# A change to a kernel

A Trainium2 kernel in raw Bass. Each change is traced through the code before it is run; then its result is given, and at the end why.

## The inputs

From the reference program:

~~~python
kernel_name = 'mk_flamingo_gated_d2_seqx_r8_1c8099'
~~~

The reference program's inputs, by name, type and shape:

~~~text
x: float32 [8, 128, 128]
ctx_1024: float32 [8, 128, 128]
mask_BxS2_bf0: bool [8, 128]
g_xattn: float32 [2]
g_ffn: float32 [2]
L0_xattn_Wq: float32 [128, 1024]
L0_xattn_Wk: float32 [128, 1024]
L0_xattn_Wv: float32 [128, 1024]
L0_xattn_Wo: float32 [1024, 128]
L0_xattn_bo: float32 [128]
L0_ffn_gate_w: float32 [12, 128]
L0_ffn_expert_bias: float32 [12]
L0_ffn_w1: float32 [8, 256, 128]
L0_ffn_w2: float32 [8, 128, 256]
L1_xattn_Wq: float32 [128, 128]
L1_xattn_bq: float32 [128]
L1_xattn_Wk: float32 [128, 128]
L1_xattn_bk: float32 [128]
L1_xattn_Wv: float32 [128, 128]
L1_xattn_bv: float32 [128]
L1_xattn_Wo: float32 [128, 128]
L1_xattn_bo: float32 [128]
L1_ffn_router_w: float32 [128, 8]
L1_ffn_router_b: float32 [8]
L1_ffn_routed_w1: float32 [8, 128, 64]
L1_ffn_routed_w3: float32 [8, 128, 64]
L1_ffn_routed_w2: float32 [8, 64, 128]
L1_ffn_shared_w1: float32 [2, 128, 64]
L1_ffn_shared_w3: float32 [2, 128, 64]
L1_ffn_shared_w2: float32 [2, 64, 128]
~~~

## The kernel

This version passes the check below. Parts that the changes do not touch are left out, as marked.

~~~python
import math
from contextlib import ExitStack
import numpy as np
import concourse.bass as bass
from concourse import mybir
F32 = mybir.dt.float32
F32R = mybir.dt.float32r
BF16 = mybir.dt.bfloat16
U8 = mybir.dt.uint8
ALU = mybir.AluOpType
ACT = mybir.ActivationFunctionType
X = mybir.AxisListType.X
P = 128
B = 8
T = B * P
HALF = T // 2
HB = B // 2
H4 = 4
G = 4
DH0 = 64
SCALE0 = DH0 ** -0.5
DH1 = 8
SCALE1 = DH1 ** -0.5
E0, E0F = 12, 8
E1, E1S = 8, 10
F1 = 64
C1 = E1S * F1 // P
STEPS = 2 * G
UNITS = 2 * STEPS
N0 = 2 * E0F
N1 = 2 * C1
MASKED = -float(2 ** 100)
EPS = 1e-5
def pair1(n):
    return (n % C1 - 1) % C1
def ring_order():
    uses = [("k", 0, 0), ("k", 0, 1), ("t", 0, 0), ("v", 0, 0), ("q", 0, 0), ("q", 0, 1), ("v", 0, 1)]
    for u in range(UNITS):
        s = u // 2 + 1
        if s < STEPS:
            uses += ([("k", s, 0), ("q", s, 0), ("k", s, 1)] if u % 2 == 0 else
                     [("q", s, 1), ("v", s, 0), ("v", s, 1)])
        uses += {4: [("t", 0, 1)], 12: [("t", 1, 0)], 13: [("l", 0, 0)], 14: [("k1", 0), ("k1", 1)],
                 15: [("v1", 0), ("v1", 1)]}.get(u, [])
        uses += {8: [("y0", 0, 0)], 9: [("y0", 0, 1)]}.get(u, [])
    for n in range(N0):
        uses += {0: [("y0", 1, 0)], 1: [("y0", 1, 1)], 5: [("t", 1, 1)], 6: [("l", 0, 1)], 10: [("t", 2, 0)],
                 11: [("q1", 0)]}.get(n, [])
    for b in range(B + 1):
        if b < B:
            uses.append(("m", b))
        uses += {0: [("t", 2, 1)], 1: [("q1", 1)], 5: [("y1", 0, 0), ("y1", 0, 1)], 7: [("t", 3, 0)],
                 B: [("l", 1, 0)]}.get(b, [])
        if b:
            uses.append(("o", b - 1))
    uses += [("y1", 1, 0), ("y1", 1, 1), ("g", 0), ("t", 3, 1)]
    for n in range(1, N1):
        if pair1(n) < C1 - 1:
            uses.append(("b", n))
        uses += {2: [("l", 1, 1)], 4: [("g", 1)]}.get(n, [])
    return uses
RING = ring_order()
USE = {name: k for k, name in enumerate(RING)}
AREAS = [("s", 0, 0), ("s", 0, 1)]
for seq in range(B):
    AREAS += [("s", seq + 1, 0), ("s", seq + 1, 1)] if seq + 1 < B else []
    AREAS += [("t", seq, 0), ("t", seq, 1)]
AREA = {name: k for k, name in enumerate(AREAS)}
def build(nc, x, ctxT, mask, g_x, g_f, w0, wo0, bo0, gw0, gb0, f0w1, f0w2,
          wqk1, bqk1, wv1, bv1, wo1, bo1, gw1, gb1, f1w13, f1w2,
          ident, causal, k_rows, zeros, col_sel, pairs, rev0, rev1, out):
    with ExitStack() as ctx:
        def sb(name, shape, dt=F32):
            return ctx.enter_context(nc.sbuf_tensor(name, shape, dt))
        def sem(name):
            return ctx.enter_context(nc.semaphore(name))
# ... lines 77 to 90 left out
        maskb = sb("maskb", [P, B, P], BF16)
        warm_sb = sb("warm_sb", [P, 512], BF16)
        row_of = sb("row_of", [P, 2, 32])
        tanh_g = sb("tanh_g", [P, 4])
# ... lines 95 to 110 left out
        q1s = arena_r[:, 0:4 * T].rearrange("p (i t) -> p i t", i=4)
# ... lines 112 to 119 left out
        PT = sb("PT", [P, 2, H4, P])
# ... lines 121 to 123 left out
        R = sb("R", [P, 2 * P])
# ... lines 125 to 133 left out
        q1_hi = sb("q1_hi", [P, HALF], F32R)
        q1_lo = sb("q1_lo", [P, HALF], F32R)
        v1f = sb("v1f", [P, B, P])
        NM = sb("NM", [P, P])
# ... lines 138 to 153 left out
        f1_hi, f1_lo = f1_r[:, 0], f1_r[:, 1]
        k1_hi, k1_lo = f1_r[:, 0, 0:T], f1_r[:, 1, 0:T]
        f1_w2 = sb("f1_w2", [P, C1, P])
        hid = sb("hid", [P, 2, 2, HALF])
        row_dram = nc.dram_tensor("row_dram", (2, P, T), F32, kind="Internal").ap()
        k_dram = nc.dram_tensor("k_dram", (16, 24, T), F32, kind="Internal").ap()
        q_dram = nc.dram_tensor("q_dram", (2, 16, 24, HALF), F32, kind="Internal").ap()
        SP, TP, OC, MB = (ctx.enter_context(nc.psum_tensor(n, [P, 2, 512], F32)) for n in ("SP", "TP", "OC", "MB"))
        SLOT = [SP, TP, OC]
        def half(h):
            return slice(HALF * h, HALF * (h + 1))
        def seqs(h):
            return slice(HB * h, HB * (h + 1))
        def batch(b):
            return slice(P * b, P * (b + 1))
        def by_seq(ap):
            return ap.rearrange("p (b k) -> p b k", b=HB)
        def nth(n, h):
            return 2 * n + h + 1
        def area(*name):
            return AREA[name] % 3, AREA[name] // 3
        in_x = [sem("in_x0"), sem("in_x1")]
        in_ctx = [sem("in_ctx0"), sem("in_ctx1")]
        in_id, in_mask, in_misc, in_r0, in_f0, in_f0w2, in_wo, in_w1, in_wv1, in_r1, in_f1, in_f1w2 = (
            sem(n) for n in ("in_id", "in_mask", "in_misc", "in_r0", "in_f0", "in_f0w2", "in_wo", "in_w1", "in_wv1",
                             "in_r1", "in_f1", "in_f1w2"))
        in_rows = sem("in_rows")
        in_w0 = [sem("in_w0a"), sem("in_w0b")]
        consts, ctx_hi, ctx_lo, mask_done, tanh_done, bog_done, bqk_done = (
            sem(n) for n in ("consts", "ctx_hi", "ctx_lo", "mask_done", "tanh_done", "bog_done", "bqk_done"))
        w_first = sem("w_first")
        w_hi, w_lo, f0_his, f0_los, f1_his, f1_los, w1_his, w1_los = (
            sem(n) for n in ("w_hi", "w_lo", "f0_his", "f0_los", "f1_his", "f1_los", "w1_his", "w1_los"))
        full = [sem("full0"), sem("full1")]
        logit_in = sem("logit_in")
        q_ready, k_ready, v_ready = sem("q_ready"), sem("k_ready"), sem("v_ready")
        scores, masked, maxed, shifted, turned, expd, o_full, o_sum, o_done = (
            sem(n) for n in ("scores", "masked", "maxed", "shifted", "turned", "expd", "o_full", "o_sum", "o_done"))
        stat, rstds, normed_, hi_, lo_, flat_, biased, res = (
            sem(n) for n in ("stat", "rstd", "xn", "xhi", "xlo", "xflat", "biased", "res"))
        diff, ediff, gated = ([sem(f"{n}{i}") for i in range(2)] for n in ("diff", "ediff", "gated"))
        h_full, hid_done, y_full, added = (sem(n) for n in ("h_full", "hid_done", "y_full", "added"))
        k1_his, k1_los, v1_done, v1_clear, v1_pad, k_moved = (
            sem(n) for n in ("k1_his", "k1_los", "v1_done", "v1_clear", "v1_pad", "k_moved"))
        warm_set = sem("warm_set")
        row_made, row_sent, row_moved = sem("row_made"), sem("row_sent"), sem("row_moved")
        k_sent, q_sent = sem("k_sent"), [sem("q_sent0"), sem("q_sent1")]
        q1_his, q1_los = sem("q1_his"), sem("q1_los")
        q_moved = [sem("q_moved0"), sem("q_moved1")]
        slot_full = [sem(f"slot_full{i}") for i in range(3)]
        maxed1, shifted1, expd1, o_sum1, o_done1 = (
            sem(n) for n in ("maxed1", "shifted1", "expd1", "o_sum1", "o_done1"))
        gate_hi, gate_lo, pairs_done, in_pairs = sem("gate_hi"), sem("gate_lo"), sem("pairs_done"), sem("in_pairs")
        h1_full, silu1, up1, y1_full = (sem(n) for n in ("h1_full", "silu1", "up1", "y1_full"))
        fin, stored = sem("fin"), sem("stored")
        order = {e: [sem(f"{e}_order"), 0] for e in ("dve", "pool")}
        def link(eng, name, ins):
            c = order[name]
            c[1] += 1
            ins.then_inc(c[0], 1)
            eng.wait_ge(c[0], c[1])
        def ring(name):
            return MB[:, USE[name] % 2, :]
        def wait_full(eng, name):
            eng.wait_ge(full[USE[name] % 2], USE[name] // 2 + 1)
        def ring_read(kind, a, b=0):
            return {"k": (k_ready, 2 * a + b + 1), "q": (q_ready, 2 * a + b + 1), "v": (v_ready, 2 * a + b + 1),
                    "t": (flat_, nth(a // 2, b)) if a % 2 else (lo_, nth(a, b)), "l": (logit_in, nth(a, b)),
                    "y0": (res, 2 * a + b + 1), "y1": (res, 4 + 2 * a + b + 1),
                    "k1": (k1_los, a + 1), "v1": (v1_done, a + 1), "q1": (q1_los, a + 1),
                    "m": (shifted1, a + 1), "o": (o_done1, a + 1), "g": (gate_lo, a + 1),
                    "b": (up1, 2 * a + 2)}[kind]
        def area_read(kind, b, j):
            return (maxed1 if kind == "s" else expd1), 2 * b + j + 1
        block = ctx.enter_context(nc.Block())
        @block.sync
        def _(sp):
            def spread(dst, src, n, s):
                sp.dma_start(dst, src.rearrange("(a t) -> a t", a=1).to_broadcast([P, n])).then_inc(s, 16)
            xt = x.rearrange("b t d -> t b d")
            sp.dma_start(x_sb[:, seqs(0), :], xt[:, seqs(0), :]).then_inc(in_x[0], 16)
# ... lines 235 to 238 left out
            sp.dma_start(x_sb[:, seqs(1), :], xt[:, seqs(1), :]).then_inc(in_x[1], 16)
            sp.dma_start(ctx_f[:, half(1)], ctxT[:, half(1)]).then_inc(in_ctx[1], 16)
            sp.dma_start(w0_raw[:, 1], w0[1]).then_inc(in_w0[1], 16)
            sp.dma_start(k_rows_sb[:], k_rows).then_inc(in_rows, 16)
# ... lines 243 to 245 left out
            spread(bo_sb[:, 1], bo1, P, in_misc)
            for g in range(2, G):
                sp.wait_ge(*((w_first, 2) if g == 2 else (w_lo, 2)))
                sp.dma_start(w0_raw[:, g % 2], w0[g]).then_inc(in_w0[g % 2], 16)
            sp.dma_start(wo_sb[:], wo0.rearrange("c p n -> p c n")).then_inc(in_wo, 16)
            sp.dma_start(gw_sb[0][:], gw0).then_inc(in_r0, 16)
            spread(gb_sb[0][:], gb0, E0, in_r0)
            spread(rev_sb[0][:], rev0, E0, in_r0)
            sp.dma_start(ew_raw[:].rearrange("p (e n) -> p e n", e=E0F), f0w1.rearrange("e p n -> p e n")
                         ).then_inc(in_f0, 16)
            sp.dma_start(f0_w2[:].rearrange("p e c n -> p e (c n)"), f0w2.rearrange("e p n -> p e n")
                         ).then_inc(in_f0w2, 16)
            sp.dma_start(w1_raw[:], wqk1).then_inc(in_w1, 16)
            sp.dma_start(bqk_raw[:], bqk1).then_inc(in_w1, 16)
            sp.dma_start(wv1_sb[:], wv1).then_inc(in_wv1, 16)
            spread(bv1_sb[:], bv1, P, in_wv1)
            sp.dma_start(wo1_sb[:], wo1).then_inc(in_wv1, 16)
            spread(col_sel_sb[:].rearrange("p i n -> p (i n)"), col_sel, 4 * P, in_wv1)
            sp.dma_start(gw_sb[1][:], gw1).then_inc(in_r1, 16)
            spread(gb_sb[1][:], gb1, E1, in_r1)
            spread(rev_sb[1][:], rev1, E1, in_r1)
            def split_heads(dram, hi, lo, parts, sent):
                for c in range(3):
                    sp.dma_start(dram[:, DH1 * c:DH1 * (c + 1), :], (hi, lo)[parts[c]].bitcast(F32)).then_inc(sent, 16)
                sp.wait_ge(sent, 48)
            def place_heads(dst, dram, tok, moved):
                for j in range(4):
                    sp.dma_start(dst[32 * j:32 * j + 24, :, tok].bitcast(F32),
                                 dram.rearrange("(j i) r t -> j r i t", j=4)[j]).then_inc(moved, 16)
            sp.wait_ge(row_made, 2)
            for n in range(2):
                sp.dma_start(row_dram[n], f1_r[:, n, 0:T].bitcast(F32)).then_inc(row_sent, 16)
            sp.wait_ge(row_sent, 32)
            wait_full(sp, ("v", STEPS - 1, 1))
            for n, dst in enumerate((k1s, q1s)):
                for j in range(4):
                    sp.dma_start(dst[32 * j + 24:32 * j + 32].bitcast(F32),
                                 row_dram[n].rearrange("(j i r) t -> j r i t", j=4, i=4)[j]).then_inc(row_moved, 16)
            sp.wait_ge(scores, UNITS)
            spread(v1pad.rearrange("p b i n -> p (b i n)"), zeros, 4 * T, v1_clear)
            sp.wait_ge(k1_los, 2)
            split_heads(k_dram, k1_hi, k1_lo, (0, 1, 0), k_sent)
            place_heads(k1s, k_dram, slice(0, T), k_moved)
            sp.wait_ge(f0_los, 4)
            sp.dma_start(ew_raw[:, 0:2 * P * C1].rearrange("p (e n) -> p e n", e=C1), f1w13.rearrange("e p n -> p e n")
                         ).then_inc(in_f1, 16)
            sp.wait_ge(v1_done, 2)
            sp.dma_start(pair_raw, pairs).then_inc(in_pairs, 16)
            sp.dma_start(f1_w2[:], f1w2.rearrange("e p n -> p e n")).then_inc(in_f1w2, 16)
            for h in range(2):
                sp.wait_ge(q1_los, h + 1)
                split_heads(q_dram[h], q1_hi[:], q1_lo[:], (0, 0, 1), q_sent[h])
                place_heads(q1s, q_dram[h], half(h), q_moved[h])
            ot = out.rearrange("b t d -> t b d")
            for k in range(4):
                sp.wait_ge(fin, k + 1)
                sp.dma_start(ot[:, 2 * k:2 * k + 2, :], xn[:, 2 * k:2 * k + 2, :]).then_inc(stored, 16)
            sp.wait_ge(stored, 64)
        @block.gpsimd
        def _(pool):
            g = nc.gpsimd
            def const(dst, value):
                g.memset(dst, value).then_inc(consts, 1)
            def rstd_of(n, h):
                pool.wait_ge(stat, nth(n, h))
                if n == h == 0:
                    pool.wait_ge(consts, 1)
                link(pool, "pool", g.tensor_scalar(var_eps[:, seqs(h)], mv[:, seqs(h), 1], EPS, None, ALU.add))
                g.tensor_tensor(rstd[:, seqs(h)], var_eps[:, seqs(h)], neg_half[:, seqs(h)], ALU.pow
                                ).then_inc(rstds, 1)
            def split_w0(gr, part):
                sl = slice(0, 512) if part == 0 else slice(512, 768)
                pool.wait_ge(w_hi, 2 * gr + part + 1)
                g.tensor_tensor(w0_lo[:, gr, sl], w0_raw[:, gr % 2, sl], w0_hi[:, gr, sl].bitcast(F32), ALU.subtract
                                ).then_inc(w_lo, 1)
            def split_f0(piece):
                sl = slice(512 * piece, 512 * (piece + 1))
                pool.wait_ge(f0_his, piece + 1)
                g.tensor_tensor(f0_lo[:, sl], ew_raw[:, sl], f0_hi[:, sl].bitcast(F32), ALU.subtract
                                ).then_inc(f0_los, 1)
            def split_f1(piece):
                sl = slice(320 * piece, 320 * (piece + 1))
                pool.wait_ge(f1_his, piece + 1)
                g.tensor_tensor(f1_lo[:, sl], ew_raw[:, sl], f1_hi[:, sl].bitcast(F32), ALU.subtract
                                ).then_inc(f1_los, 1)
            def add_bias(n, h):
                pool.wait_ge(normed_, HB * nth(n, h))
                pool.wait_ge(bog_done, 2)
                g.tensor_tensor(x_sb[:, seqs(h), :], x_sb[:, seqs(h), :],
                                bog[:, n // 2].unsqueeze(1).to_broadcast([P, HB, P]), ALU.add).then_inc(biased, 1)
            def shift(u, b):
                pool.wait_ge(maxed, 2 * u + b + 1)
                g.tensor_tensor(S_sb[:, b], S_sb[:, b], nmax[:, b].unsqueeze(2).to_broadcast([P, H4, P]), ALU.add
                                ).then_inc(shifted, 1)
            def best_difference(n, h):
                pool.wait_ge(diff[n], h + 1)
                g.tensor_tensor(rs[:, 3, :], euler[:], rs[:, 2, :], ALU.pow).then_inc(ediff[n], 1)
            g.memset(warm_sb[:], 0.0).then_inc(warm_set, 1)
            const(neg_half[:], -0.5)
            g.memset(k1_lo.bitcast(F32), 0.0).then_inc(row_made, 1)
            rstd_of(0, 0)
            const(euler[:], math.e)
# ... lines 348 to 378 left out
        def _(act):
            sc = nc.scalar
            def split_ctx(h):
                act.wait_ge(in_ctx[h], 16)
                sc.activation(ctxT_hi[:, half(h)], ctx_f[:, half(h)], ACT.Copy).then_inc(ctx_hi, 1)
            def split_w0(gr, part):
                sl = slice(0, 512) if part == 0 else slice(512, 768)
                act.wait_ge(in_w0[gr % 2], 16 * (gr // 2 + 1))
                sc.activation(w0_hi[:, gr, sl], w0_raw[:, gr % 2, sl], ACT.Copy).then_inc(w_hi, 1)
            def split_f0(piece):
                sl = slice(512 * piece, 512 * (piece + 1))
                act.wait_ge(in_f0, 16)
                sc.activation(f0_hi[:, sl], ew_raw[:, sl], ACT.Copy).then_inc(f0_his, 1)
            def split_f1(piece):
                sl = slice(320 * piece, 320 * (piece + 1))
                act.wait_ge(in_f1, 16)
                if piece == 0:
                    act.wait_ge(k_sent, 48)
                sc.activation(f1_hi[:, sl], ew_raw[:, sl], ACT.Copy).then_inc(f1_his, 1)
            def split_w1(j):
                sl = slice(P * j, P * (j + 1))
                act.wait_ge(in_w1, 32)
                sc.activation(w1_hi[:, sl], w1_raw[:, sl], ACT.Copy, scale=SCALE1 if j == 0 else 1.0
                              ).then_inc(w1_his, 1)
            def xnT_hi_copy(n, h):
                name = ("t", n, h)
                wait_full(act, name)
                sc.activation(xnT_hi[:, half(h)], ring(name), ACT.Copy).then_inc(hi_, 1)
            def queries0(s, p):
                name = ("q", s, p)
                wait_full(act, name)
                if s > 1:
                    act.wait_ge(scores, 2 * (s - 1))
                ins = sc.activation(qT[:, s % 2, p, :], ring(name), ACT.Copy, scale=SCALE0)
                ins.then_inc(q_ready, 1)
            def keys0(s, p):
                name = ("k", s, p)
                wait_full(act, name)
                if s > 1:
                    act.wait_ge(scores, 2 * (s - 1))
                ins = sc.activation(kT[:, s % 2, p, :], ring(name), ACT.Copy)
                ins.then_inc(k_ready, 1)
            def values0(s, w):
                name = ("v", s, w)
                wait_full(act, name)
                if s > 1:
                    act.wait_ge(o_full, 2 * (s - 1))
                ins = sc.activation(v0[:, s % 2, 2 * w:2 * w + 2, :], ring(name).rearrange("p (b n) -> p b n", b=2),
                                    ACT.Copy)
                ins.then_inc(v_ready, 1)
            def exp0(u, b):
                act.wait_ge(turned, 2 * u + b + 1)
                if u:
                    act.wait_ge(o_full, u)
                sc.activation(PT[:, b], TP[:, b, :].rearrange("p (h q) -> p h q", h=H4), ACT.Exp).then_inc(expd, 1)
            def keys1(h):
                name = ("k1", h)
                wait_full(act, name)
                act.wait_ge(bqk_done, 1)
                act.wait_ge(row_sent, 32)
                sc.activation(k1_hi[:, half(h)], ring(name), ACT.Identity, bias=bqk[:, 1:2]).then_inc(k1_his, 1)
            def key_rows():
                act.wait_ge(in_rows, 16)
                act.wait_ge(row_made, 1)
                sc.activation(k1_hi, k1_lo.bitcast(F32), ACT.Identity, bias=k_rows_sb[:, 0:1]).then_inc(row_made, 1)
            def queries1(h):
                name = ("q1", h)
                wait_full(act, name)
                if h:
                    act.wait_ge(q_sent[0], 48)
                sc.activation(q1_hi[:], ring(name), ACT.Identity, bias=bqk[:, 0:1]).then_inc(q1_his, 1)
            def values1(h, i):
                act.wait_ge(v1_done, h + 1)
                act.wait_ge(v1_clear, 16)
                heads = slice(HB * h, HB * (h + 1)), slice(None), slice(DH1 * i, DH1 * (i + 1))
                sc.activation(v1pad[:, :, i].rearrange("p b (j d) -> p b j d", j=4)[:, *heads],
                              v1f[:].rearrange("p b (j d) -> p b j d", j=4)[:, *heads], ACT.Copy).then_inc(v1_pad, 1)
            def silu0(n, c):
                act.wait_ge(h_full, 2 * n + c + 1)
                if n > 1:
                    act.wait_ge(y_full, n - 1)
                bank = (SP, TP)[n % 2]
                sc.activation(hid[:, n % 2, c, :], bank[:, c, :], ACT.Silu).then_inc(hid_done, 1)
# ... lines 462 to 471 left out
            def silu_1(n):
                act.wait_ge(h1_full, n + 1)
                if n > 1:
                    act.wait_ge(up1, 2 * (n - 1))
                bank = (OC, SP)[n % 2]
                sc.activation(hid[:, n % 2, 0, :], bank[:, 0, :], ACT.Silu).then_inc(silu1, 1)
            def gates_hi(h):
                name = ("g", h)
                wait_full(act, name)
                if h:
                    act.wait_ge(up1, 2 * C1)
                else:
                    act.wait_ge(q_sent[1], 48)
                sc.activation(gateT_hi, ring(name)[0:E1, :], ACT.Copy).then_inc(gate_hi, 1)
            def pair_rows():
                act.wait_ge(in_pairs, 16)
                sc.activation(pair_sel, pair_raw, ACT.Copy).then_inc(pairs_done, 1)
            act.dma_start(ctx_f[:, half(0)], ctxT[:, half(0)]).then_inc(in_ctx[0], 16)
            split_w0(0, 0)
            split_ctx(0)
# ... lines 492 to 546 left out
        def _(dve):
            v = nc.vector
            def statistics(n, h):
                if n == 0:
                    dve.wait_ge(in_x[h], 16)
                for b in range(HB * h, HB * (h + 1)):
                    ins = v.bn_stats(stats[:, b, :], x_sb[:, b, :])
                link(dve, "dve", ins)
                for b in range(HB * h, HB * (h + 1)):
                    ins = v.bn_aggr(mv[:, b, :], stats[:, b, :])
                ins.then_inc(stat, 1)
            def normed(n, h):
                dve.wait_ge(rstds, nth(n, h))
                dve.wait_ge(stat, nth(n, h))
                for b in range(HB * h, HB * (h + 1)):
                    v.scalar_tensor_tensor(xn[:, b, :], x_sb[:, b, :], mv[:, b, 0:1], rstd[:, b:b + 1].to_broadcast([P, P]),
                                           ALU.subtract, ALU.mult).then_inc(normed_, 1)
            def xnT_lo_copy(n, h):
                name = ("t", n, h)
                dve.wait_ge(hi_, nth(n, h))
                ins = v.tensor_tensor(xnT_lo[:, half(h)], ring(name), xnT_hi[:, half(h)].bitcast(F32), ALU.subtract)
                ins.then_inc(lo_, 1)
                if n % 2:
                    v.tensor_copy(xnT[:], ring(name)).then_inc(flat_, 1)
            def split_ctx(h):
                dve.wait_ge(ctx_hi, h + 1)
                v.tensor_tensor(ctxT_lo[:, half(h)], ctx_f[:, half(h)], ctxT_hi[:, half(h)].bitcast(F32), ALU.subtract
                                ).then_inc(ctx_lo, 1)
            def split_w0(part):
                sl = slice(0, 512) if part == 0 else slice(512, 768)
                dve.wait_ge(w_hi, part + 1)
                v.tensor_tensor(w0_lo[:, 0, sl], w0_raw[:, 0, sl], w0_hi[:, 0, sl].bitcast(F32), ALU.subtract
                                ).then_inc(w_first, 1)
            def make_mask(h):
                dve.wait_ge(in_mask, 32)
                v.scalar_tensor_tensor(maskb[:, seqs(h), :], by_seq(mask_u8[:, half(h)]), MASKED,
                                       causal_sb[:].unsqueeze(1).to_broadcast([P, HB, P]), ALU.mult, ALU.min
                                       ).then_inc(mask_done, 1)
            def output_bias():
                dve.wait_ge(tanh_done, 1)
                for n in range(2):
                    v.tensor_scalar(bog[:, n], bo_sb[:, n], tanh_g[:, n:n + 1], None, ALU.mult).then_inc(bog_done, 1)
# ... lines 589 to 598 left out
            def tile_max(u, b):
                dve.wait_ge(masked, 2 * u + b + 1)
                if u:
                    dve.wait_ge(shifted, 2 * (u - 1) + b + 1)
                v.tensor_reduce(nmax[:, b], S_sb[:, b], X, ALU.max, negate=True).then_inc(maxed, 1)
            def normalise(u):
                g, w = u // 2 % G, u % 2
# ... lines 606 to 620 left out
            def residual(n, h, w):
                name = ("y0" if n == 0 else "y1", h, w)
                b = HB * h + 2 * w
                wait_full(dve, name)
                dve.wait_ge(biased, nth(n, h))
                ins = v.scalar_tensor_tensor(x_sb[:, b:b + 2, :], ring(name)[:, 0:2 * P].rearrange("p (b d) -> p b d", b=2),
                                             tanh_g[:, n:n + 1], x_sb[:, b:b + 2, :], ALU.mult, ALU.add)
                ins.then_inc(res, 1)
            def stats_after(n, h):
                dve.wait_ge(res, 2 * nth(n // 2, h))
                statistics(n, h)
            def route_best(n, h, parts=(0, 1)):
# ... lines 633 to 636 left out
                L = logit[:, :, 0:ne]
                def first_best(src, best, onehot):
                    link(dve, "dve", v.tensor_reduce(rs[:, best, :], src, X, ALU.max))
                    link(dve, "dve", v.tensor_tensor(t_(2), src, wide(rs[:, best, :]), ALU.is_equal))
                    link(dve, "dve", v.tensor_tensor(t_(2), t_(2), over(rev_sb[n]), ALU.mult))
                    link(dve, "dve", v.tensor_reduce(rs[:, 7, :], t_(2), X, ALU.max))
                    link(dve, "dve", v.tensor_tensor(t_(onehot), t_(2), wide(rs[:, 7, :]), ALU.is_equal))
# ... lines 644 to 656 left out
            def route_gates(n, h):
# ... lines 658 to 669 left out
                if n == 1 and h == 1:
                    wait_full(dve, ("g", 0))
                v.tensor_tensor(dst, t_(4), t_(5), ALU.add).then_inc(gated[n], 1)
                if n == 0:
                    dve.wait_ge(gated[0], h + 1)
# ... lines 675 to 679 left out
            def expert0(n):
                h, e = n // E0F, n % E0F
                dve.wait_ge(y_full, n + 1)
                if n:
                    dve.wait_ge(added, n)
                for t in range(HB):
                    b = HB * h + t
                    ins = v.scalar_tensor_tensor(x_sb[:, b, :], OC[:, n % 2, batch(t)], gate0[:, b, e:e + 1], x_sb[:, b, :],
                                                 ALU.mult, ALU.add)
                ins.then_inc(added, 1)
            def stats_of_sum(h):
                dve.wait_ge(added, E0F * (h + 1))
                statistics(2, h)
            def bias_qk():
                dve.wait_ge(in_w1, 32)
                v.tensor_scalar(bqk[:, 0:1], bqk_raw[:, 0:1], SCALE1, None, ALU.mult)
                v.tensor_copy(bqk[:, 1:2], bqk_raw[:, 1:2]).then_inc(bqk_done, 1)
            def split_w1(j):
                sl = slice(P * j, P * (j + 1))
                dve.wait_ge(w1_his, j + 1)
                v.scalar_tensor_tensor(w1_lo[:, sl], w1_raw[:, sl], SCALE1 if j == 0 else 1.0, w1_hi[:, sl].bitcast(F32),
                                       ALU.mult, ALU.subtract).then_inc(w1_los, 1)
            def keys1(h):
                name = ("k1", h)
                dve.wait_ge(k1_his, h + 1)
                ins = v.scalar_tensor_tensor(k1_lo[:, half(h)], ring(name), bqk[:, 1:2], k1_hi[:, half(h)].bitcast(F32),
                                             ALU.add, ALU.subtract)
                ins.then_inc(k1_los, 1)
            def queries1(h):
                name = ("q1", h)
                dve.wait_ge(q1_his, h + 1)
                ins = v.scalar_tensor_tensor(q1_lo[:], ring(name), bqk[:, 0:1], q1_hi[:].bitcast(F32),
                                             ALU.add, ALU.subtract)
                ins.then_inc(q1_los, 1)
            def values1(h):
                name = ("v1", h)
                wait_full(dve, name)
                dve.wait_ge(in_wv1, 64)
                ins = v.tensor_tensor(v1f[:, seqs(h), :], by_seq(ring(name)),
                                      bv1_sb[:].unsqueeze(1).to_broadcast([P, HB, P]), ALU.add)
                ins.then_inc(v1_done, 1)
            def max1(b, j):
                slot, k = area("s", b, j)
                dve.wait_ge(slot_full[slot], k + 1)
                ins = v.tensor_reduce(NM[:].rearrange("p (j r) -> p j r", r=32)[:, 2 * j:2 * j + 2, 24:28],
                                      SLOT[slot][:].rearrange("p j (i k) -> p j i k", i=4), X, ALU.max, negate=True)
                ins.then_inc(maxed1, 1)
            def shift1(b):
                name = ("m", b)
                wait_full(dve, name)
                if b % HB == 0:
                    dve.wait_ge(q_moved[b // HB], 64)
                v.tensor_tensor(q1s[:, :, batch(b)], q1s[:, :, batch(b)].bitcast(F32),
                                ring(name)[:, 0:P].unsqueeze(1).to_broadcast([P, 4, P]), ALU.add).then_inc(shifted1, 1)
            def normalise1(b):
                name = ("o", b)
                wait_full(dve, name)
                if b:
                    dve.wait_ge(o_done1, b)
                v.reciprocal(R1[:], ring(name)[:, P:2 * P]).then_inc(o_sum1, 1)
                dve.wait_ge(o_sum1, b + 1)
                ins = v.tensor_tensor(oT1[:, batch(b)], ring(name)[:, 0:P], R1[:], ALU.mult)
                ins.then_inc(o_done1, 1)
            def hidden1(n):
                h, c = n // C1, pair1(n)
                dve.wait_ge(silu1, n + 1)
                if n > 1:
                    dve.wait_ge(y1_full, n - 1)
                bank = (OC, SP)[n % 2]
                ins = v.tensor_tensor(hid[:, n % 2, 1, :], hid[:, n % 2, 0, :], bank[:, 1, :], ALU.mult)
                if c == C1 - 1:
                    ins.then_inc(up1, 2)
                else:
                    ins.then_inc(up1, 1)
                    wait_full(dve, ("b", n))
                    dve.wait_ge(up1, 2 * n + 1)
                    v.tensor_tensor(hid[:, n % 2, 1, :], hid[:, n % 2, 1, :], ring(("b", n)), ALU.mult).then_inc(up1, 1)
            def gates_lo(h):
                dve.wait_ge(gate_hi, h + 1)
                v.tensor_tensor(gateT_lo, ring(("g", h))[0:E1, :], gateT_hi.bitcast(F32), ALU.subtract
                                ).then_inc(gate_lo, 1)
            def finish(h, w):
                b = HB * h + 2 * w
                dve.wait_ge(y1_full, C1 * (h + 1))
                v.scalar_tensor_tensor(xn[:, b:b + 2, :], TP[:, h, 2 * P * w:2 * P * (w + 1)].rearrange("p (b d) -> p b d", b=2),
                                       tanh_g[:, 3:4], x_sb[:, b:b + 2, :], ALU.mult, ALU.add).then_inc(fin, 1)
# ... lines 766 to 771 left out
            make_mask(0)
            hooks = {1: [lambda: split_ctx(1)], 2: [lambda: statistics(0, 1), output_bias], 3: [lambda: normed(0, 1)],
                     4: [lambda: xnT_lo_copy(0, 1)], 5: [lambda: make_mask(1)],
                     10: [lambda: stats_after(1, 0), bias_qk],
# ... lines 776 to 791 left out
            hooks = {0: [lambda: residual(0, 1, 0)], 1: [lambda: residual(0, 1, 1), lambda: stats_after(1, 1)],
                     3: [lambda: normed(1, 1)], 4: [lambda: xnT_lo_copy(1, 1)],
                     5: [lambda: route_best(0, 1, (0,))], 6: [lambda: route_best(0, 1, (1,))],
                     7: [lambda: stats_of_sum(0), lambda: route_gates(0, 1)], 8: [lambda: normed(2, 0)],
                     9: [lambda: xnT_lo_copy(2, 0)], 10: [lambda: queries1(0)]}
            for n in range(N0):
                expert0(n)
                for hook in hooks.get(n, ()):
                    hook()
            stats_of_sum(1)
# ... lines 802 to 804 left out
            normed(2, 1)
            early = {1: [lambda: queries1(1)], 7: [lambda: xnT_lo_copy(3, 0)]}
            mid = {0: [lambda: xnT_lo_copy(2, 1)], 5: [lambda: residual(1, 0, 0), lambda: residual(1, 0, 1)]}
            late = {5: [lambda: stats_after(3, 0)], 6: [lambda: normed(3, 0)]}
# ... lines 809 to 823 left out
            residual(1, 1, 0)
            residual(1, 1, 1)
            stats_after(3, 1)
            route_gates(1, 0)
            hooks = {0: [lambda: normed(3, 1), lambda: gates_lo(0)], 1: [lambda: xnT_lo_copy(3, 1)],
                     2: [lambda: route_best(1, 1)], 3: [lambda: route_gates(1, 1)], 4: [lambda: gates_lo(1)],
                     5: [lambda: finish(0, 0), lambda: finish(0, 1)]}
            for n in range(N1):
                hidden1(n)
                for hook in hooks.get(n, ()):
                    hook()
            finish(1, 0)
            finish(1, 1)
        @block.tensor
        def _(pe):
            mm = nc.tensor.matmul
            taken = [0]
            def take(name):
                k = USE[name]
                assert taken[0] == k, (name, k, taken[0])
                taken[0] += 1
                if k > 1:
                    pe.wait_ge(*ring_read(*RING[k - 2]))
                return MB[:, k % 2, :]
            def done(name, ins):
                ins.then_inc(full[USE[name] % 2], 1)
            def three(out_, w, m, start=True, stop=True):
                mm(out_, w[0], m[0], start=True, stop=False)
                mm(out_, w[0], m[1], start=False, stop=False)
                return mm(out_, w[1], m[0], start=False, stop=True)
            def keep_clock(dst, times):
                for _ in range(times):
                    mm(dst, warm_sb[:, 0:P], warm_sb[:, 0:dst.shape[-1]], start=True, stop=True)
            def xn_transposes(n, h):
                name = ("t", n, h)
                bank = take(name)
                pe.wait_ge(normed_, HB * nth(n, h))
                if n == h == 0:
                    pe.wait_ge(in_id, 16)
                for b in range(HB):
                    ins = nc.tensor.transpose(bank[:, batch(b)], xn[:, HB * h + b, :], id_sb[:])
                done(name, ins)
            def weights0(s, part):
                if s == 0:
                    pe.wait_ge(w_first, part + 1)
                elif s < G:
                    pe.wait_ge(w_lo, 2 * s + part - 1)
            def keys0(s, p):
                h, g = s // G, s % G
                name = ("k", s, p)
                bank = take(name)
                weights0(s, 0)
                if g == 0:
                    pe.wait_ge(ctx_lo, h + 1)
                c = slice(256 + P * p, 256 + P * (p + 1))
                done(name, three(bank, (w0_hi[:, g, c], w0_lo[:, g, c]), (ctxT_hi[:, half(h)], ctxT_lo[:, half(h)])))
            def queries0(s, p):
                h, g = s // G, s % G
                name = ("q", s, p)
                bank = take(name)
                if g == 0:
                    pe.wait_ge(lo_, nth(0, h))
                c = slice(P * p, P * (p + 1))
                done(name, three(bank, (w0_hi[:, g, c], w0_lo[:, g, c]), (xnT_hi[:, half(h)], xnT_lo[:, half(h)])))
            def values0(s, w):
                h, g = s // G, s % G
                name = ("v", s, w)
                bank = take(name)
                weights0(s, 1)
                for b in range(2):
                    o = batch(HB * h + 2 * w + b)
                    ins = three(bank[:, 256 * b:256 * (b + 1)], (ctxT_hi[:, o], ctxT_lo[:, o]),
                                (w0_hi[:, g, 512:768], w0_lo[:, g, 512:768]))
                done(name, ins)
            def scores0(u):
                s, w = u // 2, u % 2
# ... lines 900 to 903 left out
                for b in range(2):
                    o = batch(2 * w + b)
                    for p in range(2):
                        for r in range(2):
                            rows = slice(DH0 * r, DH0 * (r + 1))
                            ins = mm(SP[:, r, P * (2 * b + p):P * (2 * b + p + 1)], qT[rows, s % 2, p, o],
                                     kT[rows, s % 2, p, o], start=True, stop=True)
                ins.then_inc(scores, 1)
            def turn0(u, b):
                pe.wait_ge(shifted, 2 * u + b + 1)
                if u:
                    pe.wait_ge(expd, 2 * (u - 1) + b + 1)
                for i in range(H4):
                    ins = nc.tensor.transpose(TP[:, b, P * i:P * (i + 1)], S_sb[:, b, i, :], id_sb[:])
                ins.then_inc(turned, 1)
# ... lines 919 to 937 left out
            def output0(h, w):
                name = ("y0", h, w)
                bank = take(name)
                pe.wait_ge(o_done, 8 * h + 7 + w)
                pe.wait_ge(in_wo, 16)
                for b in range(2):
                    for k in range(8):
                        ins = mm(bank[:, batch(b)], oT[:, k, batch(2 * w + b)], wo_sb[:, k, :], start=(k == 0), stop=(k == 7))
                done(name, ins)
            def logits(n, h):
                name = ("l", n, h)
                bank = take(name)
                ne = E0 if n == 0 else E1
                pe.wait_ge(flat_, nth(n, h))
                pe.wait_ge((in_r0, in_r1)[n], 48)
                for b in range(HB):
                    ins = mm(bank[:, ne * b:ne * (b + 1)], xnT[:, batch(b)], gw_sb[n][:], start=True, stop=True)
                done(name, ins)
            def hidden0(n):
                h, e = n // E0F, n % E0F
                if n == 0:
                    pe.wait_ge(f0_los, 4)
                    pe.wait_ge(masked, 2 * UNITS)
                    pe.wait_ge(lo_, nth(1, 0))
                elif n == 1:
                    pe.wait_ge(expd, 2 * UNITS)
                else:
                    pe.wait_ge(hid_done, 2 * (n - 1))
                if n == E0F:
                    pe.wait_ge(lo_, nth(1, 1))
                for c in range(2):
                    o = slice(2 * P * e + P * c, 2 * P * e + P * (c + 1))
                    three((SP, TP)[n % 2][:, c, :], (f0_hi[:, o], f0_lo[:, o]), (xnT_hi[:, half(h)], xnT_lo[:, half(h)])
                          ).then_inc(h_full, 1)
            def expert0(n):
                e = n % E0F
                pe.wait_ge(hid_done, 2 * (n + 1))
                if n == 0:
                    pe.wait_ge(in_f0w2, 16)
                    pe.wait_ge(o_done, UNITS)
                elif n > 1:
                    pe.wait_ge(added, n - 1)
                for t in range(HB):
                    for c in range(2):
                        ins = mm(OC[:, n % 2, batch(t)], hid[:, n % 2, c, batch(t)], f0_w2[:, e, c, :],
                                 start=(c == 0), stop=(c == 1))
                ins.then_inc(y_full, 1)
            def keys1(h):
                name = ("k1", h)
                bank = take(name)
                pe.wait_ge(w1_los, 2)
                done(name, three(bank, (w1_hi[:, P:2 * P], w1_lo[:, P:2 * P]), (ctxT_hi[:, half(h)], ctxT_lo[:, half(h)])))
            def values1(h):
                name = ("v1", h)
                bank = take(name)
                pe.wait_ge(in_wv1, 64)
                for b in range(HB):
                    ins = mm(bank[:, batch(b)], ctx_f[:, batch(HB * h + b)], wv1_sb[:], start=True, stop=True)
                done(name, ins)
            def queries1(h):
                name = ("q1", h)
                bank = take(name)
                pe.wait_ge(lo_, nth(2, h))
                done(name, three(bank, (w1_hi[:, 0:P], w1_lo[:, 0:P]), (xnT_hi[:, half(h)], xnT_lo[:, half(h)])))
            def slot_for(kind, b, j):
                slot, k = area(kind, b, j)
                if k:
                    pe.wait_ge(*area_read(*AREAS[AREA[kind, b, j] - 3]))
                elif slot == 2:
                    pe.wait_ge(added, N0)
                else:
                    pe.wait_ge(hid_done, 2 * N0)
                return slot
            def scores1(b, j):
                slot = slot_for("s", b, j)
                pe.wait_ge(k_moved, 64)
                pe.wait_ge(q_moved[b // HB], 64)
                if b == 0:
                    pe.wait_ge(row_moved, 128)
                for i in range(4):
                    for r in range(2):
                        rows = slice(32 * (2 * j + r), 32 * (2 * j + r + 1))
                        ins = mm(SLOT[slot][:, r, batch(i)], q1s[rows, i, batch(b)], k1s[rows, i, batch(b)],
                                 start=True, stop=True)
                ins.then_inc(slot_full[slot], 1)
            def turned1(b, j):
                slot = slot_for("t", b, j)
                pe.wait_ge(shifted1, b + 1)
                for i in range(4):
                    for r in range(2):
                        rows = slice(32 * (2 * j + r), 32 * (2 * j + r + 1))
                        ins = mm(SLOT[slot][:, r, batch(i)], k1s[rows, i, batch(b)], q1s[rows, i, batch(b)],
                                 start=True, stop=True)
                ins.then_inc(slot_full[slot], 1)
            def maxima1(b):
                name = ("m", b)
                bank = take(name)
                if b == 0:
                    keep_clock(bank[:, 256:512], 24)
                pe.wait_ge(maxed1, 2 * (b + 1))
                done(name, nc.tensor.transpose(bank[:, 0:P], NM[:], id_sb[:]))
            def outputs1(b):
                bank = take(("o", b))
                pe.wait_ge(expd1, 2 * (b + 1))
                pe.wait_ge(v1_pad, 4 * (b // HB + 1))
                for i in range(4):
                    for j in range(4):
                        rows = slice(32 * j, 32 * (j + 1))
                        mm(bank[rows, 0:P], v1pad[:, b, i, rows], PT1[:, b % 2, j, i, :], start=(i == 0), stop=(i == 3))
                for i in range(4):
                    for j in range(4):
                        rows = slice(32 * j, 32 * (j + 1))
                        ins = mm(bank[rows, P:2 * P], col_sel_sb[:, i, rows], PT1[:, b % 2, j, i, :],
                                 start=(i == 0), stop=(i == 3))
                done(("o", b), ins)
            def output1(h, w):
                name = ("y1", h, w)
                bank = take(name)
                pe.wait_ge(o_done1, HB * h + 2 * w + 2)
                for b in range(2):
                    ins = mm(bank[:, batch(b)], oT1[:, batch(HB * h + 2 * w + b)], wo1_sb[:], start=True, stop=True)
                done(name, ins)
            def hidden1(n):
                h, c = n // C1, pair1(n)
                if n == 0:
                    pe.wait_ge(f1_los, 4)
                    pe.wait_ge(lo_, nth(3, 0))
                    pe.wait_ge(*area_read("t", B - 2, 1))
                elif n == 1:
                    pe.wait_ge(*area_read("t", B - 1, 0))
                elif n > 1:
                    pe.wait_ge(up1, 2 * (n - 1))
                    if n == C1:
                        pe.wait_ge(lo_, nth(3, 1))
                for k in range(2):
                    o = slice(2 * P * c + P * k, 2 * P * c + P * (k + 1))
                    ins = three((OC, SP)[n % 2][:, k, :], (f1_hi[:, o], f1_lo[:, o]), (xnT_hi[:, half(h)], xnT_lo[:, half(h)]))
                ins.then_inc(h1_full, 1)
# ... lines 1076 to 1095 left out
            def spread_gates(n):
                name = ("b", n)
                bank = take(name)
                pe.wait_ge(pairs_done, 1)
                pe.wait_ge(gate_lo, n // C1 + 1)
                c = pair1(n)
                mm(bank, pair_sel[:, c, :], gateT_hi, start=True, stop=False)
                done(name, mm(bank, pair_sel[:, c, :], gateT_lo, start=False, stop=True))
            pe.wait_ge(warm_set, 1)
            keep_clock(SP[:, 0, :], 20)
            keys0(0, 0)
            keys0(0, 1)
            xn_transposes(0, 0)
            values0(0, 0)
            queries0(0, 0)
            queries0(0, 1)
            values0(0, 1)
            hooks = {4: [lambda: xn_transposes(0, 1)], 12: [lambda: xn_transposes(1, 0)], 13: [lambda: logits(0, 0)],
                     14: [lambda: keys1(0), lambda: keys1(1)], 15: [lambda: values1(0), lambda: values1(1)]}
            pe.wait_ge(consts, 6)
            for u in range(UNITS + 1):
# ... lines 1117 to 1119 left out
                if s < STEPS:
                    if u % 2 == 0:
                        keys0(s, 0)
                    else:
                        queries0(s, 1)
                if u:
                    outputs0(u - 1)
                if s < STEPS:
                    if u % 2 == 0:
                        queries0(s, 0)
                    else:
                        values0(s, 0)
                    turn0(u, 0)
                    if u % 2 == 0:
                        keys0(s, 1)
                    else:
                        values0(s, 1)
                for hook in hooks.get(u, ()):
                    hook()
                if u < UNITS:
                    if s >= STEPS:
                        turn0(u, 0)
                    turn0(u, 1)
                if u in (8, 9):
                    output0(0, u - 8)
                if u == UNITS - 1:
                    hidden0(0)
            hooks = {0: [lambda: output0(1, 0)], 1: [lambda: output0(1, 1)], 5: [lambda: xn_transposes(1, 1)],
                     6: [lambda: logits(0, 1)], 10: [lambda: xn_transposes(2, 0)], 11: [lambda: queries1(0)]}
            for n in range(N0):
                for hook in hooks.get(n, ()):
                    hook()
                if n + 1 < N0:
                    hidden0(n + 1)
                expert0(n)
            hooks = {0: [lambda: xn_transposes(2, 1)], 1: [lambda: queries1(1)],
                     5: [lambda: output1(0, 0), lambda: output1(0, 1)], 7: [lambda: xn_transposes(3, 0)]}
            scores1(0, 0)
            scores1(0, 1)
            scores1(1, 0)
            for b in range(B):
                maxima1(b)
                if b + 1 < B:
                    if b:
                        scores1(b + 1, 0)
                    scores1(b + 1, 1)
                for hook in hooks.get(b, ()):
                    hook()
                if b:
                    outputs1(b - 1)
                turned1(b, 0)
                turned1(b, 1)
            logits(1, 0)
            hidden1(0)
            outputs1(B - 1)
            hidden1(1)
            output1(1, 0)
            output1(1, 1)
            gates_turn(0)
            expert1(0)
            xn_transposes(3, 1)
            for n in range(1, N1):
                if pair1(n) < C1 - 1:
                    spread_gates(n)
                if n == 2:
                    logits(1, 1)
                if n + 1 < N1:
                    hidden1(n + 1)
                if n == 4:
                    gates_turn(1)
                expert1(n)
def kernel(**inp):
    import numpy as np
    import concourse.bacc as bacc
# ... lines 1194 to 1202 left out
    k_rows = (row % 8 == row // 8 % 4).astype(np.float32)[:, None]
    col_sel = (row[None, :] // DH1 % 4 == np.arange(4)[:, None]).astype(np.float32).reshape(4 * P)
    pairs = (row[None, None, :] // F1 + 2 * np.arange(C1 - 1)[None, :, None] == np.arange(E1)[:, None, None]).astype(np.float32)
    arrays = {
# ... lines 1207 to 1225 left out
    args = {k: nc.dram_tensor(f"in_{k}", v.shape, mybir.dt.from_np(v.dtype), kind="ExternalInput").ap()
            for k, v in arrays.items()}
    out = nc.dram_tensor("out_x", (B, P, P), F32, kind="ExternalOutput").ap()
# ... lines 1229 to 1232 left out
~~~

## The check

Each version is built for the chip and then run in the instruction-level simulator with its race detector on. The run must end, and the outputs must be finite and agree with the reference within bounds. A version can fail by a data race, a semaphore race, a deadlock, NaN or inf, wrong values, a read of memory that it has not written, or a refusal by the build. The simulator fills memory that was never written with NaN and refuses most reads of bytes that still belong to an earlier tile.

## Change 1, to the kernel above

~~~diff
--- before.py
+++ after.py
@@ -49,7 +49,7 @@
     for b in range(B + 1):
         if b < B:
             uses.append(("m", b))
-        uses += {0: [("t", 2, 1)], 1: [("q1", 1)], 5: [("y1", 0, 0), ("y1", 0, 1)], 7: [("t", 3, 0)],
+        uses += {0: [("t", 2, 1), ("q1", 1)], 5: [("y1", 0, 0), ("y1", 0, 1)], 7: [("t", 3, 0)],
                  B: [("l", 1, 0)]}.get(b, [])
         if b:
             uses.append(("o", b - 1))
@@ -264,10 +264,8 @@
             sp.dma_start(gw_sb[1][:], gw1).then_inc(in_r1, 16)
             spread(gb_sb[1][:], gb1, E1, in_r1)
             spread(rev_sb[1][:], rev1, E1, in_r1)
-            def split_heads(dram, hi, lo, parts, sent):
-                for c in range(3):
-                    sp.dma_start(dram[:, DH1 * c:DH1 * (c + 1), :], (hi, lo)[parts[c]].bitcast(F32)).then_inc(sent, 16)
-                sp.wait_ge(sent, 48)
+            def send_heads(dram, c, src, sent):
+                sp.dma_start(dram[:, DH1 * c:DH1 * (c + 1), :], src.bitcast(F32)).then_inc(sent, 16)
             def place_heads(dst, dram, tok, moved):
                 for j in range(4):
                     sp.dma_start(dst[32 * j:32 * j + 24, :, tok].bitcast(F32),
@@ -284,7 +282,9 @@
             sp.wait_ge(scores, UNITS)
             spread(v1pad.rearrange("p b i n -> p (b i n)"), zeros, 4 * T, v1_clear)
             sp.wait_ge(k1_los, 2)
-            split_heads(k_dram, k1_hi, k1_lo, (0, 1, 0), k_sent)
+            for c, src in enumerate((k1_hi, k1_lo, k1_hi)):
+                send_heads(k_dram, c, src, k_sent)
+            sp.wait_ge(k_sent, 48)
             place_heads(k1s, k_dram, slice(0, T), k_moved)
             sp.wait_ge(f0_los, 4)
             sp.dma_start(ew_raw[:, 0:2 * P * C1].rearrange("p (e n) -> p e n", e=C1), f1w13.rearrange("e p n -> p e n")
@@ -293,9 +293,15 @@
             sp.dma_start(pair_raw, pairs).then_inc(in_pairs, 16)
             sp.dma_start(f1_w2[:], f1w2.rearrange("e p n -> p e n")).then_inc(in_f1w2, 16)
             for h in range(2):
+                sp.wait_ge(q1_his, h + 1)
+                send_heads(q_dram[h], 0, q1_hi[:], q_sent[h])
+                send_heads(q_dram[h], 1, q1_hi[:], q_sent[h])
                 sp.wait_ge(q1_los, h + 1)
-                split_heads(q_dram[h], q1_hi[:], q1_lo[:], (0, 0, 1), q_sent[h])
-                place_heads(q1s, q_dram[h], half(h), q_moved[h])
+                send_heads(q_dram[h], 2, q1_lo[:], q_sent[h])
+                sp.wait_ge(q_sent[h], 48)
+                for w in range(2):
+                    tok = slice(2 * P * w, 2 * P * (w + 1))
+                    place_heads(q1s[:, :, half(h)][:, :, tok], q_dram[h][:, :, tok], slice(0, 2 * P), q_moved[h])
             ot = out.rearrange("b t d -> t b d")
             for k in range(4):
                 sp.wait_ge(fin, k + 1)
@@ -727,8 +733,8 @@
             def shift1(b):
                 name = ("m", b)
                 wait_full(dve, name)
-                if b % HB == 0:
-                    dve.wait_ge(q_moved[b // HB], 64)
+                if b % 2 == 0:
+                    dve.wait_ge(q_moved[b // HB], 64 * (b % HB // 2 + 1))
                 v.tensor_tensor(q1s[:, :, batch(b)], q1s[:, :, batch(b)].bitcast(F32),
                                 ring(name)[:, 0:P].unsqueeze(1).to_broadcast([P, 4, P]), ALU.add).then_inc(shifted1, 1)
             def normalise1(b):
@@ -1011,7 +1017,7 @@
             def scores1(b, j):
                 slot = slot_for("s", b, j)
                 pe.wait_ge(k_moved, 64)
-                pe.wait_ge(q_moved[b // HB], 64)
+                pe.wait_ge(q_moved[b // HB], 64 * (b % HB // 2 + 1))
                 if b == 0:
                     pe.wait_ge(row_moved, 128)
                 for i in range(4):
@@ -1152,7 +1158,7 @@
                 if n + 1 < N0:
                     hidden0(n + 1)
                 expert0(n)
-            hooks = {0: [lambda: xn_transposes(2, 1)], 1: [lambda: queries1(1)],
+            hooks = {0: [lambda: xn_transposes(2, 1)],
                      5: [lambda: output1(0, 0), lambda: output1(0, 1)], 7: [lambda: xn_transposes(3, 0)]}
             scores1(0, 0)
             scores1(0, 1)
@@ -1165,10 +1171,14 @@
                     scores1(b + 1, 1)
                 for hook in hooks.get(b, ()):
                     hook()
+                turned1(b, 0)
                 if b:
                     outputs1(b - 1)
-                turned1(b, 0)
+                else:
+                    keep_clock(ring(("m", b))[:, 256:512], 16)
                 turned1(b, 1)
+                if b == 0:
+                    queries1(1)
             logits(1, 0)
             hidden1(0)
             outputs1(B - 1)
~~~

### Trace

1. The hunks in diff order.
   - `ring_order`: `("q1", 1)` moves from b=1 to b=0, after `("t", 2, 1)`. This touches the MB banks, `full` and `ring_read` predecessors.
   - SP helper: `split_heads` becomes `send_heads`, one DMA per call, and its inner wait goes.
   - Key send: three `send_heads`, then `sp.wait_ge(k_sent, 48)`.
   - Query send: parts 0 and 1 go after `q1_his`, part 2 after `q1_los`. Then come two `place_heads` of 256 tokens each, eight DMAs on `q_moved[h]`.
   - DVE `shift1`: waits 64 or 128 on `q_moved[b // HB]` at even b.
   - PE `scores1`: waits 64 or 128 in the same way.
   - PE hook: `queries1(1)` leaves hook 1.
   - PE loop: `turned1(b, 0)` moves ahead of `outputs1(b - 1)`. At b=0, 16 warm matmuls go into `ring(("m", 0))[:, 256:512]`, and `queries1(1)` follows `turned1(0, 1)`.

2. Ring order against PE order. The new list reads m0, t(2,1), q1(1), m1, o0, m2, o1. PE takes m0 in `maxima1(0)`, t(2,1) in hook 0, q1(1) after `turned1(0, 1)`, m1 in `maxima1(1)`, and o0 in `outputs1(0)`. The assertion `taken[0] == k` holds. From m2 on, the positions equal the old ones.

3. New predecessors. q1(1) waits on m0, `shifted1` >= 1, which `turned1(0, 0)` has already waited for. m1 waits on t(2,1), `lo_` >= nth(2,1) = 6, from `mid[0]` on DVE. o0 waits on q1(1), `q1_los` >= 2. Could the last one close a cycle?
   DVE holds `early = {1: [lambda: queries1(1)]}` and reads q1(1) after PE's matmuls, which need only `lo_` >= 6 and m0 read. ACT's `queries1(1)` needs `q_sent[0]` >= 48, which SP reaches from half 0 alone. The DVE loop and the ACT loop are left out, so the exact place is unseen. The old order also demanded q1(1) before m2. No cycle shows in the printed lines.

4. Warm matmuls in the m0 bank. DVE reads `ring(name)[:, 0:P]` of that bank in `shift1(0)`; PE writes columns 256:512. A concurrent read would be a bank × quadrant collision even with disjoint columns. `turned1(0, 0)` stands just before on PE and has `pe.wait_ge(shifted1, b + 1)` = 1, incremented by that very DVE instruction. The read is finished. Each matmul has `start=True`, and no accumulation group is open in that bank. q1(1) uses index k+2, the same bank, later on the in-order PE, and its first matmul has start=True. The bank is safe. `warm_sb` was written under `warm_set` and waited for.

5. `turned1(b, 0)` before `outputs1(b - 1)`. For b=1 the area is index 8; index 5 is t(0,1), so it waits `expd1` >= 2. b=4: index 20 against 17 = t(3,1), `expd1` >= 8. b=7: index 30 against 27 = s(7,1), `maxed1` >= 16, from scores issued at b=6. `shifted1` >= b+1 depends on m(b), already issued by PE. `outputs1(b-1)` waits `expd1` >= 2b, which comes from turns issued in the previous trip. Nothing needed by these waits lies behind them on PE. The guard of `PT1[:, b % 2]` in `exp1` is left out; o(b-2) is issued a whole trip earlier, so its completion remains reachable.

6. Key send. Three DMAs, total 48, wait 48: all bytes landed before `place_heads(k1s, ...)`. The same writes as before, with sources hi, lo, hi. The count is a full total.

7. Query send, sources. `q_sent[h]` receives three increments of 16, and SP and ACT wait 48. Parts 0 and 1 read `q1_hi` after `q1_his` >= h+1. Part 2 reads `q1_lo` after `q1_los` >= h+1. For half 1, ACT overwrites `q1_hi` only after `act.wait_ge(q_sent[0], 48)`, and DVE overwrites `q1_lo` after `q1_his` >= 2, which follows that. Both buffers are protected. SP waits `q_sent[h]` 48 before reading `q_dram[h]`.

8. Query placement, shapes. `q1s[:, :, half(h)][:, :, tok]` is [128, 4, 256], and `dst[32 * j:32 * j + 24, :, slice(0, 256)]` is [24, 4, 256]. The DRAM side, `q_dram[h][:, :, tok]`, is (16, 24, 256), rearranged to r i t = [24, 4, 256] per j. Shapes agree, and the partition step stays in dim 0. Rows 24:32 come from `row_moved`, still waited at b=0.

9. Query placement, counts. For h=0, w=0 issues four DMAs (j=0..3) with `.then_inc(moved, 16)` on `q_moved[0]`; w=1 at once issues four more on the same semaphore. SP has no wait between the two calls: inside the `for w` loop there are only `tok` and `place_heads`. The possible total is 128.
   The readers: `pe.wait_ge(q_moved[b // HB], 64 * (b % HB // 2 + 1))` gives 64 for b=0,1 and 128 for b=2,3. `dve.wait_ge` at b=0 gives 64, at b=2 gives 128. For half 1, b=4 gives 64 and b=6 gives 128.
   Question: does 64 mean that the four w=0 DMAs have landed? The Trainium skill's DMA page says completion is not FIFO per issuing engine, and that with several DMAs in flight on one semaphore, a wait on an intermediate multiple of 16 can pass on the later DMA's engine completions. Here engine completions from the eight DMAs can mix to make 64, for example all of j=0..2 of w=0 with some of j=3 of w=0 and some of w=1. Early engine completions of the later copies can then fill the count while parts of partitions 96:120 of tokens 0..255 are not there yet.
   Nothing else orders `scores1(0, 0)` after the w=0 copies: the other waits are `k_moved`, `row_moved` and the slot. The wait at 64 can therefore be met by different increments.

10. Did the old code have such a wait? Old `q_moved[h]` had four DMAs and a wait of 64, the whole total. In the printed lines, `k_moved` 64, `row_moved` 128, `q_sent` 48, `k_sent` 48, `in_wv1` 64 and `stored` 64 are also whole totals. `in_w0` at 16 is passed before its next DMA: SP first waits `w_first` or `w_lo`, which follow the split that waited for the former load. So step 9's intermediate target is new, with no such gate behind it.

11. The w=1 wait of 128 is a full total and sound. The disjoint writes of w=1 into tokens 256..511, while PE reads tokens 0..255, do not overlap. The fault is the 64 alone, at b=0 and b=4.

12. Weighing. Ring order, bank reuse, shapes and reordered turns hold on the printed lines. The wait for 64 with eight DMAs outstanding is certain in the program, whichever copy lands first. Its consequence is a possible unordered read of `q1s`, but the ambiguous wait itself is met first, at `scores1(0, 0)`. The forecast is a semaphore race on `q_moved[0]`; a data race on `q1s` is the second candidate.

Verdict before the run: it fails with a semaphore race (chance of passing: 6 in 100).

### Result

The version failed with a semaphore race.

~~~text
SemaphoreRace: PE (I-3318) waits for semaphore $183 q_moved0 >= 64, which can be met by SP (I-119) (incremented it to 16), SP (I-120) (incremented it to 32), SP (I-121) (incremented it to 48), SP (I-122) (incremented it to 64) and also by SP (I-123) (incremented it to 80), SP (I-124) (incremented it to 96), SP (I-125) (incremented it to 112), SP (I-126) (incremented it to 128): on hardware the wait may pass after either.
~~~

## Trying a fix

Step 9 found this: PE (I-3318) is the `q_moved0 >= 64` wait, SP I-119 to I-122 are the `w=0` copies, and I-123 to I-126 the `w=1` copies. `q_moved[1]` repeats it. One semaphore per half and `w` makes every 64 a full total without serialising the copies.

~~~diff
--- before.py
+++ after.py
@@ -200,5 +200,5 @@
         k_sent, q_sent = sem("k_sent"), [sem("q_sent0"), sem("q_sent1")]
         q1_his, q1_los = sem("q1_his"), sem("q1_los")
-        q_moved = [sem("q_moved0"), sem("q_moved1")]
+        q_moved = [sem(f"q_moved{i}") for i in range(4)]
         slot_full = [sem(f"slot_full{i}") for i in range(3)]
         maxed1, shifted1, expd1, o_sum1, o_done1 = (
@@ -302,5 +302,5 @@
                 for w in range(2):
                     tok = slice(2 * P * w, 2 * P * (w + 1))
-                    place_heads(q1s[:, :, half(h)][:, :, tok], q_dram[h][:, :, tok], slice(0, 2 * P), q_moved[h])
+                    place_heads(q1s[:, :, half(h)][:, :, tok], q_dram[h][:, :, tok], slice(0, 2 * P), q_moved[2 * h + w])
             ot = out.rearrange("b t d -> t b d")
             for k in range(4):
@@ -735,5 +735,5 @@
                 wait_full(dve, name)
                 if b % 2 == 0:
-                    dve.wait_ge(q_moved[b // HB], 64 * (b % HB // 2 + 1))
+                    dve.wait_ge(q_moved[b // 2], 64)
                 v.tensor_tensor(q1s[:, :, batch(b)], q1s[:, :, batch(b)].bitcast(F32),
                                 ring(name)[:, 0:P].unsqueeze(1).to_broadcast([P, 4, P]), ALU.add).then_inc(shifted1, 1)
@@ -1018,5 +1018,5 @@
                 slot = slot_for("s", b, j)
                 pe.wait_ge(k_moved, 64)
-                pe.wait_ge(q_moved[b // HB], 64 * (b % HB // 2 + 1))
+                pe.wait_ge(q_moved[b // 2], 64)
                 if b == 0:
                     pe.wait_ge(row_moved, 128)
~~~

Each of four semaphores receives exactly four increments of 16, and `b // 2` selects the copies that hold sequence b, so no later copy can meet a 64. Two more semaphores should fit. The remaining risk is the left-out ACT loop: o0 now needs `q1_los` >= 2 before `turned1(1, 1)`, so a late ACT `queries1(1)` could deadlock. A pass is likely. Chance of passing: 85 in 100.

The patched version passed the check.

The pass confirms that four semaphores remove the semaphore race, and that the moved `queries1(1)` caused no deadlock in the check, the risk that the forecast left open because the ACT loop is not printed; the patched version was not run on a chip. The patch cures the fault and gives up only two more semaphores, with both groups of copies still in flight together. A wait on SP for 64 between the two `place_heads` calls would also make the 64 certain, but it would hold back the `w=1` copies; it was not run.

## Why change 1 failed

The deciding rule is in the message and on the DMA page of the Trainium skill: completion is not FIFO per issuing engine, so an intermediate count does not tell which bytes landed. Before the change, the wait was for the full total of the four DMAs of a half. A chip could be harmed: `scores1` could read rows of `q1s` that have not landed. That harm was not run.

The trace in hindsight. The forecast was right, by the right cause. Step 9 decided it, and step 10 correctly separated this wait from the passing ones, which are whole totals or, for `in_w0`, are passed before the next DMA is issued. Step 11 places the fault at b=0 and b=4 only; as step 9 says for b=1, PE waits for the same 64 at b=1, and it does so again at b=5. The patch changes those waits too.

Steps 3 and 5 rested partly on left-out lines: the DVE and ACT loops and `exp1`. The patched version keeps the new ring order, `turned1(b, 0)` ahead of `outputs1(b - 1)`, and the warm matmuls of step 4 in the m0 bank, so its pass settles these in the simulator only. The second candidate, a data race on `q1s`, has the same cause, and the patched version shows none.

To carry over. When one DMA transfer is split into parts that are awaited separately, list all DMAs that can be in flight on the semaphore at each wait. A target below their total does not identify which part landed, unless the remaining increments are ordered after the wait or after the increments that it counts. A wait on the issuer between the parts gives that order; a semaphore for each part makes each target a full total instead.
